# A change to a kernel

A Trainium2 kernel in raw Bass. Each change is traced through the code before it is run; then its result is given, and at the end why.

## The inputs

From the reference program:

~~~python
kernel_name = 'mk_seq_preln_d2_jaxref_r8_4417a1'
~~~

The reference program's inputs, by name, type and shape:

~~~text
L0_attn_x: float32 [2, 1024, 128]
L0_attn_ln1_g: float32 [2, 128]
L0_attn_ln1_b: float32 [2, 128]
L0_attn_ln2_g: float32 [2, 128]
L0_attn_ln2_b: float32 [2, 128]
L0_attn_wq: float32 [2, 128, 128]
L0_attn_bq: float32 [2, 128]
L0_attn_wk: float32 [2, 128, 128]
L0_attn_bk: float32 [2, 128]
L0_attn_wv: float32 [2, 128, 128]
L0_attn_bv: float32 [2, 128]
L0_attn_wo: float32 [2, 128, 128]
L0_attn_w1: float32 [2, 128, 512]
L0_attn_b1: float32 [2, 512]
L0_attn_w2: float32 [2, 512, 128]
L0_ffn_wqkv: float32 [2, 128, 1536]
L0_ffn_q_scale: float32 [2, 64]
L0_ffn_k_scale: float32 [2, 64]
L0_ffn_wo: float32 [2, 512, 128]
L0_ffn_ln_g: float32 [2, 128]
L0_ffn_ln_b: float32 [2, 128]
L0_ffn_w1: float32 [2, 128, 682]
L0_ffn_b1: float32 [2, 682]
L0_ffn_w2: float32 [2, 341, 128]
L0_ffn_b2: float32 [2, 128]
L1_attn_qkv_w: float32 [128, 384]
L1_attn_qkv_b: float32 [384]
L1_attn_rq_w: float32 [128, 32]
L1_attn_rq_b: float32 [32]
L1_attn_rkv_w: float32 [128, 64]
L1_attn_rkv_b: float32 [64]
L1_attn_rout_w: float32 [32, 128]
L1_attn_rout_b: float32 [128]
L1_attn_out_w: float32 [128, 128]
L1_attn_out_b: float32 [128]
L1_attn_gl_w: float32 [8, 1]
L1_attn_gr_w: float32 [8, 1]
L1_ffn_Wr: float32 [128, 64]
L1_ffn_br: float32 [64]
L1_ffn_Wup: float32 [64, 128, 32]
L1_ffn_bup: float32 [64, 32]
L1_ffn_Wgate: float32 [64, 128, 32]
L1_ffn_bgate: float32 [64, 32]
L1_ffn_Wdown: float32 [64, 32, 128]
L1_ffn_bdown: float32 [64, 128]
~~~

## The kernel

This version passes the check below. Parts that the changes do not touch are left out, as marked.

~~~python
from collections import namedtuple
from contextlib import ExitStack
import numpy as np
import concourse.bass as bass
from concourse import mybir
P = 128
T = 2048
SEQ = 1024
NB = T // SEQ
NT = T // P
TPS = SEQ // P
CH = 512
NCH = T // CH
# ... lines 14 to 19 left out
POOL = SEQ // LAT
E = 64
EH = 32
GROUP = 64
NGRP = T // GROUP
BUDGET = NGRP * 16
EBLK = E * EH // P
# ... lines 27 to 36 left out
def build(nc, a, out):
    ctx = ExitStack()
    with ctx, nc.allow_non_contiguous_dma(reason="biases as columns, one element per partition"):
        uses = {}
        def sb(name, shape, dt=F32, stack=ctx):
            uses[name] = uses.get(name, 0) + 1
            return stack.enter_context(nc.sbuf_tensor(name if uses[name] == 1 else f"{name}_{uses[name]}", shape, dt))
        groups = {}
        def sems(phase, names, stack=ctx):
            if (phase, stack) not in groups:
                groups[phase, stack] = [stack.enter_context(nc.semaphore(f"{phase}_{n}")) for n in names.split()]
# ... lines 48 to 57 left out
            def step(ins):
                count[0] += 1
                ins.then_inc(sem, 1)
                eng.wait_ge(sem, base + count[0])
            return step
        psb = ctx.enter_context(nc.psum_tensor("psb", [P, 8, CH], F32))
        X = sb("X", [P, T])
        H = sb("H", [P, T])
        XL = sb("XL", [P, T])
# ... lines 67 to 74 left out
        bank = [psb[:, i, :] for i in range(8)]
        def cs(c):
            return slice(c * CH, (c + 1) * CH)
# ... lines 78 to 80 left out
        def layer_norm(tag, src, dst, gain=None, bias=None, loads=None, shift=False, add=None, shifted=None, then=None, squares=None, twice=None, armed=None):
# ... lines 82 to 84 left out
            with ExitStack() as st:
# ... lines 86 to 109 left out
                with nc.Block() as block:
                    if loads is not None:
                        @block.sync
                        def _(sp):
                            sp.wait_ge(loaded, loads(sp, loaded))
                    if then is not None:
                        @block.sync
                        def _(sp):
                            then.fetch(sp)
                        if then.side is not None:
                            @block.gpsimd
                            def _(pool):
# ... lines 122 to 126 left out
                    def _(pe):
                        def deviate(c):
                            if add is not None:
                                pe.wait_ge(moved, c + 1)
                            if shift:
                                o = 1 if c * CH % SEQ == 0 else 0
                                pe.matmul(bank[c], centres[0][:], src[:, cs(c)], start=True, stop=False)
                                last = pe.matmul(psb[:, c, o:CH], centres[1][:], src[:, c * CH + o - 1:(c + 1) * CH - 1], start=False, stop=True)
# ... lines 135 to 176 left out
                    def _(act):
# ... lines 178 to 210 left out
                    if shifted is not None:
                        @block.gpsimd
                        def _(pool):
# ... lines 214 to 217 left out
                    def _(dve):
# ... lines 219 to 258 left out
        def project_add(tag, weights, sources, dst):
            g = summed, added = sems("project", "summed added")
            with nc.Block() as block:
                @block.tensor
                def _(pe):
                    for c in range(NCH):
                        for j, w in enumerate(weights):
# ... lines 266 to 268 left out
                def _(dve):
# ... lines 270 to 273 left out
        def full_attention(tag, QH, QL, KH, KL, V, scale, result, bias, loads):
            KB = SEQ // P
            units = [(n, h) for n in range(NT) for h in range(2)]
            NU = len(units)
# ... lines 278 to 280 left out
            with ExitStack() as st:
                pr = sb(f"{tag}_pr", [P, NP, SEQ], stack=st)
# ... lines 283 to 295 left out
                with nc.Block() as block:
                    @block.sync
                    def _(sp):
                        sp.wait_ge(loaded, loads(sp, loaded))
                    @block.gpsimd
                    def _(pool):
                        for u in range(NU):
# ... lines 303 to 305 left out
                            pool.tensor_tensor(p, p, rs[:, u % 2:u % 2 + 1].broadcast_to([P, SEQ]), ALU.mult).then_inc(scaled, 1)
                    @block.tensor
                    def _(pe):
                        def scores(u):
# ... lines 310 to 313 left out
                            for i, (q, k) in enumerate(((QH, KH), (QH, KL), (QL, KH))):
                                for a2 in range(2):
                                    r = slice(64 * a2, 64 * a2 + 64)
                                    keys = slice(b * SEQ + a2 * CH, b * SEQ + (a2 + 1) * CH)
# ... lines 318 to 354 left out
                    def _(dve):
# ... lines 356 to 392 left out
                    def _(act):
# ... lines 394 to 408 left out
                        for u in range(NU):
                            if u + 2 < NU:
# ... lines 411 to 413 left out
        def window_attention(tag, Q, K, V, VS, masks, prs, pt, scale, weights, dst, first):
            HW = SEQ // 2 // 64
# ... lines 416 to 420 left out
            with ExitStack() as st:
# ... lines 422 to 425 left out
                def first_token(n):
                    b, half, j = groups[n]
                    return b * SEQ + half * CH
                def sview(n):
                    return psb[:, 2 * (n % 2):2 * (n % 2) + 2, :].rearrange("p a (w n) -> p (a w) n", n=P)
                with nc.Block() as block:
                    @block.sync
                    def _(sp):
                        first.fetch(sp)
                    @block.gpsimd
                    def _(pool):
# ... lines 437 to 443 left out
                    def _(pe):
# ... lines 445 to 464 left out
                        def turn(n):
                            pe.wait_ge(scaled, n + 1)
                            for a2, kept in enumerate((kept_a, kept_v)):
# ... lines 468 to 486 left out
                        def project(c):
                            pe.wait_ge(exped, NG - 1 + c // 2)
                            pe.wait_ge(normed, 4 * c + 4)
                            for j, w in enumerate(weights):
# ... lines 491 to 506 left out
                    def _(dve):
# ... lines 508 to 524 left out
                        def put(n):
# ... lines 526 to 528 left out
                            dve.tensor_copy(Q[:, j, t:t + CH], bank[6 + n % 2]).then_inc(normed, 1)
# ... lines 530 to 550 left out
                    def _(act):
# ... lines 552 to 573 left out
        def local_maxima(tag, Q, KM, masks, ends, first, MT):
            NG = 2 * NT
            g = scored, maxed, split, turned, moved, cleared = sems("maxima", "scored maxed split turned moved cleared")
            with ExitStack() as st:
# ... lines 578 to 585 left out
                with nc.Block() as block:
                    @block.tensor
                    def _(pe):
# ... lines 589 to 635 left out
                    def _(dve):
# ... lines 637 to 649 left out
                    def _(pool):
# ... lines 651 to 664 left out
        def local_attention(tag, K, QM, VM, MT, masks, minus, ident2, halves, scale, result, bias, acc, ahead, tail):
            NG = 2 * NT
            NP = 2
            g = scored, exped, mixed, cleared, added, parted, joined, swapped, biased, inverted, normed, pooled = sems(
                "local", "scored exped mixed cleared added parted joined swapped biased inverted normed pooled")
            with ExitStack() as st:
# ... lines 671 to 677 left out
                with nc.Block() as block:
                    @block.gpsimd
                    def _(pool):
                        pool.memset(acc, 0.0).then_inc(cleared, 1)
                        for n in range(NT):
# ... lines 683 to 686 left out
                            for i in range(2):
                                if n or i:
                                    pool.wait_ge(joined, 2 * n + i)
# ... lines 690 to 693 left out
                                pool.tensor_tensor(j[:, i, :], m[:, 0, :], m[:, 1, :], ALU.add).then_inc(joined, 1)
                        tail.side(pool)
                    @block.tensor
                    def _(pe):
# ... lines 698 to 746 left out
                    def _(act):
# ... lines 748 to 756 left out
                    def _(dve):
# ... lines 758 to 765 left out
                        def norm(n):
                            own, total = (both[:, n % 2, i, :] for i in range(2))
                            dve.wait_ge(joined, 2 * n + 2)
# ... lines 769 to 799 left out
        mask = sb("F_mask", [P, 2, CH], BF16, stack=fst)
# ... lines 801 to 813 left out
        def hidden_weights(l):
# ... lines 815 to 819 left out
            for i in range(2):
                for j, (o, m) in enumerate(FFN_BLOCKS):
# ... lines 822 to 824 left out
        def rope_tables(pool, sem):
            for i in range(2):
# ... lines 827 to 830 left out
                for lo, hi in ((0, 32), (32, 0)):
                    last = pool.tensor_tensor(f[:, 1, :, lo:lo + 32], r[:, 1, :, lo:lo + 32],
                                              s[:, hi:hi + 32].unsqueeze(1).broadcast_to([P, TPS, 32]), ALU.mult)
# ... lines 834 to 836 left out
        def shift_upper(act, src, dst, c):
            o = c * CH + (1 if c * CH % SEQ == 0 else 0)
            act.activation(dst[P // 2:P, o:(c + 1) * CH], src[P // 2:P, o - 1:(c + 1) * CH - 1], ACT.Copy)
        HEADS, DH = 2, 64
        with ExitStack() as st:
# ... lines 842 to 849 left out
            rot = sb("A_rot", [P, SEQ], stack=st)
# ... lines 851 to 867 left out
            with ExitStack() as st:
                xtok = sb("xtok", [P, NT, P], stack=st)
                with nc.Block() as block:
                    @block.sync
                    def _(sp):
# ... lines 873 to 876 left out
                    def _(dve):
# ... lines 878 to 893 left out
                    def _(pe):
# ... lines 895 to 900 left out
            for l in range(LAYERS):
                with ExitStack() as sa:
# ... lines 903 to 911 left out
                    with ExitStack() as sc:
                        qf = sb("A_qf", [P, 2, CH], stack=sc)
                        kf = sb("A_kf", [P, 2, CH], stack=sc)
                        def fetch(sp):
                            sp.wait_ge(loaded, issue(sp, loaded, ffn_weights(l)))
                        def multiply(pe, ready, distribute, again=None):
                            for c in range(NCH):
                                pe.wait_ge(ready, c + 1)
                                for h in range(HEADS):
# ... lines 921 to 923 left out
                                    pe.matmul(bank[h], wq[:, h, :, :].rearrange("p i d -> p (i d)"), XL[:, cs(c)], start=True, stop=True).then_inc(q_rdy, 1)
# ... lines 925 to 928 left out
                                    pe.matmul(bank[2 + h], wk[:, h, :, :].rearrange("p i d -> p (i d)"), XL[:, cs(c)], start=True, stop=True).then_inc(k_rdy, 1)
# ... lines 930 to 935 left out
                                for j in range(4):
                                    last = pe.matmul(psb[:, 4 + c, j * P:(j + 1) * P], XL[:, (4 * c + j) * P:(4 * c + j + 1) * P],
# ... lines 938 to 942 left out
                        def combine(dve, scale):
# ... lines 944 to 947 left out
                            for c in range(NCH):
                                o = (c * CH) % SEQ
                                for h in range(HEADS):
# ... lines 951 to 955 left out
                                    dve.scalar_tensor_tensor(out=qf[:, h, :], in0=bank[h], scalar=bq[:, h:h + 1],
                                                             in1=rot[:, o:o + CH], op0=ALU.add, op1=ALU.mult).then_inc(q_out, 1)
                                    dve.wait_ge(k_rdy, n + 1)
                                    dve.scalar_tensor_tensor(out=kf[:, h, :], in0=bank[2 + h], scalar=bk[:, h:h + 1],
                                                             in1=rot[:, o:o + CH], op0=ALU.add, op1=ALU.mult).then_inc(k_out, 1)
# ... lines 961 to 992 left out
                        if l == 0:
                            layer_norm("n1", X, XL, g1[:, 0:1], b1n[:, 0:1], then=stage, twice=H, armed=armed)
                        else:
                            layer_norm("n1", H, XL, g1[:, 0:1], b1n[:, 0:1], then=stage)
# ... lines 997 to 1001 left out
                with ExitStack() as sa:
                    sg = sb("A_sg", [P, 2, CH], stack=sa)
                    hb = sb("A_hb", [P, 2, CH], stack=sa)
# ... lines 1005 to 1009 left out
                    def multiply(pe, ready, distribute):
# ... lines 1011 to 1015 left out
                        for u in range(4 * NCH):
# ... lines 1017 to 1021 left out
                            pe.matmul(bank[u % 4], w1[:, j * P:(j + 1) * P], XL[:, cs(c)], start=True, stop=True).then_inc(hid_rdy, 1)
# ... lines 1023 to 1056 left out
                    layer_norm("n2", H, XL, g2[:, 0:1], b2n[:, 0:1],
# ... lines 1058 to 1063 left out
        with ExitStack() as st:
            layer_norm("n3", X, H, add=H, shifted=XL)
            for l in range(LAYERS):
                with ExitStack() as sa:
# ... lines 1068 to 1074 left out
                    with ExitStack() as sc:
                        hs = XL
# ... lines 1077 to 1092 left out
                        def side(pool):
# ... lines 1094 to 1106 left out
                            with pool.Fori(1, HT) as i:
                                for o in range(2):
                                    finish(2 * i + o, o, False)
                        def multiply(pe, scores):
# ... lines 1111 to 1133 left out
                            with pe.Fori(2, HT) as i:
# ... lines 1135 to 1146 left out
                        def combine(dve):
                            def rope(n, o, first):
# ... lines 1149 to 1157 left out
                                def factor(s, lo, w):
                                    return tab[:, :, s, ds(t * DH + lo, w)].unsqueeze(2).broadcast_to([P, 2, HEADS, w])
# ... lines 1160 to 1170 left out
                            with dve.Fori(1, HT) as i:
                                for o in range(2):
                                    rope(2 * i + o, o, False)
                        def activate(act, exp):
# ... lines 1175 to 1197 left out
                            with act.Fori(2, HT - 1) as i:
# ... lines 1199 to 1207 left out
                        window_attention("F2", QT, KT, V, VS, mask, [u.rearrange("p (w n) -> p w n", n=P) for u in (XL[:, 0:2 * CH], XL[:, 2 * CH:T])]
# ... lines 1209 to 1215 left out
                if not more:
                    VM = sb("G_V", [P, NT, 4 * (P + GH)], stack=gst)
                    MT = sb("G_MT", [P, NB, SEQ + P], BF16, stack=gst)
# ... lines 1219 to 1231 left out
                    LO = sb("G_LO4", [P, CH], stack=gst)
# ... lines 1233 to 1250 left out
                with ExitStack() as sa:
                    gl = sb("F_gl", [P, 2, CH], stack=sa)
                    hb = sb("F_hb", [P, 2, CH], stack=sa)
                    NJ = len(FFN_BLOCKS)
                    NU = NCH * NJ
# ... lines 1256 to 1261 left out
                    def side(pool):
# ... lines 1263 to 1265 left out
                        for c in range(NCH):
                            pool.wait_ge(added, c + 1)
                            shift_lower(pool, H, XL, c)
                    def clean(pool):
# ... lines 1270 to 1275 left out
                        pool.memset(MT[:, :, SEQ:SEQ + P], 0.0)
                    def multiply(pe, ready, distribute):
# ... lines 1278 to 1282 left out
                        for u in range(NU):
# ... lines 1284 to 1289 left out
                            pe.matmul(psb[0:m, 2 * (u % 2), :], F_w1[:, FFN_HID + o:FFN_HID + o + m], XL[:, cs(c)], start=True, stop=True).then_inc(g_rdy, 1)
                            pe.matmul(psb[0:m, 2 * (u % 2) + 1, :], F_w1[:, o:o + m], XL[:, cs(c)], start=True, stop=True).then_inc(a_rdy, 1)
# ... lines 1292 to 1295 left out
                        down(NU - 1)
                        if more:
                            for _ in range(10):
                                pe.matmul(psb[:, 0, 0:P], centre[:], ident[:], start=True, stop=True)
                    def activate(act, finish):
                        finish(0)
                        act.activation(warm[:], eps[:, 0:1], ACT.Gelu)
                        for u in range(NU):
# ... lines 1304 to 1311 left out
                            if more and u > NJ and u % NJ == 2:
                                act.wait_ge(added, u // NJ)
                                shift_upper(act, H, XL, u // NJ - 1)
                        if more:
                            act.wait_ge(added, NCH)
                            shift_upper(act, H, XL, NCH - 1)
                    def combine(dve, scale):
                        def add(c):
# ... lines 1320 to 1322 left out
                            if more and c % 2 == 0:
                                dve.memset(XL[P // 2:P, c * CH:c * CH + 1], 0.0)
                        scale(2)
                        for u in range(NU):
# ... lines 1327 to 1339 left out
                    layer_norm("n4", H, XL, lg[:, 0:1], lb[:, 0:1], shift=True,
# ... lines 1341 to 1345 left out
        with ExitStack() as st:
            with ExitStack() as sa:
# ... lines 1348 to 1352 left out
                KM = sb("G_K", [P, 4, NB, P + SEQ], stack=sk)
# ... lines 1354 to 1360 left out
                def multiply(pe, ready, distribute):
                    for c in range(NCH):
                        o = 3 * (c % 2)
                        pe.wait_ge(ready, c + 1)
                        for i, out_ in enumerate((q_out, k_out)):
                            if c >= 2:
                                pe.wait_ge(out_, c - 1)
                            pe.matmul(bank[o + i], wqkv[:, i * P:(i + 1) * P], XL[:, cs(c)], start=True, stop=True).then_inc(qk_rdy, 1)
# ... lines 1369 to 1374 left out
                        for j in range(4):
                            last = pe.matmul(psb[:, o + 2, j * P:(j + 1) * P], XL[:, (4 * c + j) * P:(4 * c + j + 1) * P],
                                             wqkv[:, 2 * P:3 * P], start=True, stop=True)
                        last.then_inc(v_rdy, 1)
                def combine(dve, scale):
                    scale(2)
                    scale(3)
                    for c in range(NCH):
                        b, x = divmod(c * CH, SEQ)
# ... lines 1384 to 1387 left out
                        for h in range(4):
                            last = dve.tensor_scalar(KM[:, h, b, P + x:P + x + CH], KN[:, cs(c)], rows[:, h:h + 1], None, ALU.mult)
# ... lines 1390 to 1405 left out
                layer_norm("n5", X, XL, add=H, squares=H, then=Stage(g, fetch, pads, multiply, activate, combine))
                def average(dve, pooled):
                    step = chain(dve, pooled)
                    y = XL[:, :].rearrange("p (b l o) -> p b l o", b=NB, o=POOL)
# ... lines 1410 to 1424 left out
                rq = sb("G_rq", [P, CH], stack=sa)
# ... lines 1426 to 1431 left out
                mt = sb("G_lmt", [P, CH], BF16, stack=sa)
                inv = sb("G_linv", [P, CH], stack=sa)
# ... lines 1434 to 1440 left out
                HC = CH // 2
# ... lines 1442 to 1449 left out
                def multiply(pe, pooled, summed, closed):
                    pe.wait_ge(pooled, 3)
                    pe.wait_ge(summed, 2 * NT - 2)
                    for c in range(NCH):
                        last = pe.matmul(psb[lane(c), 4, :], wrq[:], XL[:, cs(c)], start=True, stop=True, tile_position=(0, LD * c), skip_group_check=True)
# ... lines 1455 to 1510 left out
                    for f in range(2):
                        pe.wait_ge(exped, f + 1)
                        for o in range(2):
                            for i in range(2):
                                for c in range(NCH):
                                    w = own[:, o, :] if i else rvz[:, c // 2, o, :]
                                    last = pe.matmul(psb[lane(c), f, part(i)], w, pr[:, o, c * CH + f * HC:c * CH + (f + 1) * HC], start=(o == 0 and i == 0), stop=(o == 1),
# ... lines 1518 to 1543 left out
                    for i, c in enumerate(ORDER):
# ... lines 1545 to 1548 left out
                def activate(act):
# ... lines 1550 to 1565 left out
                    for i, c in enumerate(ORDER):
# ... lines 1567 to 1583 left out
                def combine(dve, close):
# ... lines 1585 to 1596 left out
                    for b in range(NB):
                        last = dve.memset(LT[:, b * SEQ:b * SEQ + 1], 0.0)
# ... lines 1599 to 1650 left out
        PAIRS = EBLK // 2
        with ExitStack() as st:
            wr = sb("M_wr", [P, E], stack=st)
            br = sb("M_br", [P, E], stack=st)
# ... lines 1655 to 1673 left out
                    sp.dma_start(d, s).then_inc(sem, 16)
                return 16 * len(parts)
            layer_norm("n6", X, XL, loads=lambda sp, sem: issue(
                sp, sem, [(wr[:], a["L1_ffn_Wr"]), (br[:], a["L1_ffn_br"].rearrange("(o e) -> o e", o=1).broadcast_to([P, E])),
                          (qi[:], a["c_ranks"].rearrange("p (o n) -> p o n", o=2)), (tri[:], a["c_before"])] + up_weights(0, 0) + up_weights(1, 1)))
            hall = sb("M_hall", [P, EBLK * T], stack=st)
            SAB = sb("M_SAB", [P, 2, SEQ], stack=st)
            FSF = SAB[0:E, :, :].rearrange("p a n -> p (a n)")
            FS2 = sb("M_FS2", [P, T], F32R, stack=st)
            g = (loaded, load0, load1, load2, up_rdy, gate_rdy, silu, built, logit, soft, shifted, exped, scored, turned, kept,
                 compared, summed, spread, less, tied, counted, rstep, folded, chosen, split, rest, copied, joined, xturned, xkept,
                 down0, down1, picked, fs_rdy, hid, down_n, totalled, inverted, normed, closed, stored) = sems(
                "M0", "loaded load0 load1 load2 up_rdy gate_rdy silu built logit soft shifted exped scored turned kept "
                "compared summed spread less tied counted rstep folded chosen split rest copied joined xturned xkept "
                "down0 down1 picked fs_rdy hid down_n totalled inverted normed closed stored", st)
            load = (load0, load1, load2)
            down_load = (down0, down1)
            half_steps, p = [], 1
            while p < SEQ:
                k = p
                while k:
                    half_steps.append((p, k))
                    k //= 2
                p *= 2
            NHS = len(half_steps)
            full_steps, k = [], SEQ // 2
            while k >= GROUP:
                full_steps.append(k)
                k //= 2
# ... lines 1703 to 1714 stand in the diff
                    return lo, hi, to[:, :, :, 0], to[:, :, :, 1]
                to = to.rearrange("p (m a n) -> p m a n", a=2, n=n)
                return lo, hi, to[:, :, 0, :], to[:, :, 1, :]
            NL = 4
            NU = EBLK * NCH
            DURING, AFTER = 6, 4
            TAIL = DURING + AFTER
            SLOTS = 10
            pair_bank = [2 + 2 * (u % 3) if u < NU - TAIL else 0 for u in range(NU)]
            ahead = [max([v for v in range(u) if pair_bank[v] == pair_bank[u]], default=None) for u in range(NU)]
            with ExitStack() as sa, nc.Block() as block:
                ST = sb("M_ST", [P, SEQ], stack=sa)
                FAB = sb("M_FAB", [P, 3, SEQ], stack=sa)
                raw_gates = sb("M_gates", [P, SLOTS - NCH, CH], stack=sa)
                lg = FAB[:, 2, :].rearrange("p (t h e) -> p t h e", h=2, e=E)
                lows = [SAB[:, 0, i * CH:(i + 1) * CH] for i in range(2)]
                highs = [bank[i] for i in range(2)]
                sign = sb("M_sign", [P, 1], stack=sa)
                Gb = psb[:, 4:8, :].rearrange("p a n -> p (a n)")
                less_b = SAB[:, :, :].rearrange("p a n -> p (a n)").bitcast(BF16).rearrange("p (a n) -> p a n", a=2)
                tied_b = sb("M_tied", [P, 2, P], BF16, stack=sa)
                onesb = sb("M_onesb", [P, 1], BF16, stack=sa)
                onesf = sb("M_onesf", [P, 1], stack=sa)
                fold, carry = centres
                selr = sb("M_selr", [P, 2, P], F32R, stack=sa)
                hb = raw_gates[:, 0:2, :]
                m1 = sb("M_m1", [P, NT], stack=sa)
                G = sb("M_G", [P, NT], stack=sa)
                Gm = sb("M_Gm", [P, NT], stack=sa)
# ... lines 1744 to 1747 left out
                def hall_of(u):
                    b, c = divmod(u, NCH)
                    return hall[:, b * T + c * CH:b * T + (c + 1) * CH]
                def gate_of(u):
                    k = u % SLOTS
                    return H[:, cs(k)] if k < NCH else raw_gates[:, k - NCH, :]
                @block.sync
                def _(sp):
                    issue(sp, load[2], up_weights(2, 2))
                    issue(sp, loaded, [(bd[0:E, :], a["L1_ffn_bdown"]), (bd[E:P, :], a["L1_ffn_bdown"])] + down_weights(0, 0) + down_weights(1, 1))
# ... lines 1758 to 1761 left out
                    with sp.Fori(1, PAIRS) as i:
# ... lines 1763 to 1774 left out
                def _(pe):
                    def unit(u):
# ... lines 1777 to 1784 left out
                        pe.matmul(bank[k], wu[:, b % 3, :], XL[:, cs(c)], start=True, stop=True).then_inc(up_rdy, 1)
                        if ahead[u] is not None:
                            pe.wait_ge(copied, ahead[u] + 1)
                        pe.matmul(bank[k + 1], wg[:, b % 3, :], XL[:, cs(c)], start=True, stop=True).then_inc(gate_rdy, 1)
                    for h in range(2):
                        for t in range(TPS):
                            last = pe.matmul(psb[:, h, t * E:(t + 1) * E], XL[:, (h * TPS + t) * P:(h * TPS + t + 1) * P], wr[:], start=True, stop=True)
# ... lines 1792 to 1799 left out
                    for u in range(2, NU - TAIL):
                        unit(u)
                    pe.wait_ge(copied, NU - TAIL)
# ... lines 1803 to 1805 left out
                            last = pe.transpose(Gb[:, n * P:(n + 1) * P], Gc[:, n:n + 1].broadcast_to([P, P]), ident[:])
                        last.then_inc(spread, 1)
                    for i, m in enumerate(reversed(range(NT))):
                        pe.wait_ge(less, i + 1)
                        for n in range(m + 1, NT):
                            pe.matmul(psb[:, 3, n:n + 1], less_b[:, m % 2, n * P:(n + 1) * P], onesb[:], start=False, stop=False,
                                      skip_group_check=True)
                        pe.wait_ge(tied, i + 1)
                        pe.matmul(psb[:, 3, m:m + 1], tied_b[:, m % 2, :], onesb[:], start=(i == 0), stop=(i == NT - 1),
                                  skip_group_check=True).then_inc(counted, 1)
                        if 1 <= i <= NCH:
                            c = i - 1
                            if c:
                                pe.wait_ge(xkept, c)
                            for j in range(4):
                                t = 4 * c + j
                                last = pe.transpose(psb[:, 2, j * P:(j + 1) * P], X[:, t * P:(t + 1) * P], ident[:])
                            last.then_inc(xturned, 1)
                        if 7 <= i < 7 + DURING:
                            unit(NU - TAIL + i - 7)
                    pe.wait_ge(xkept, NCH)
                    pe.wait_ge(built, 6)
                    pe.wait_ge(rstep, 3)
                    pe.matmul(psb[:, 2, 0:1], fold[:], need[:, 0:1], start=True, stop=True).then_inc(folded, 1)
                    pe.wait_ge(rstep, 7)
                    pe.matmul(psb[:, 2, 2:3], fold[:], need[:, 3:4], start=True, stop=True).then_inc(folded, 1)
                    unit(NU - AFTER)
                    pe.wait_ge(rstep, 10)
                    pe.matmul(psb[:, 2, 4:5], fold[:], need[:, 5:6], start=True, stop=False)
# ... lines 1835 to 1840 stand in the diff
                    def down(u, c, o):
                        pe.wait_ge(hid, u + 1)
                        for j in range(4):
                            last = pe.matmul(psb[:, 4 + c, j * P:(j + 1) * P], hb[:, c % 2, j * P:(j + 1) * P], wd[:, o, :],
                                             start=False, stop=True, skip_group_check=True)
                        last.then_inc(down_n, 1)
                    def pair(i, first):
                        for o in range(2):
                            for c in range(NCH):
                                u = (2 * i + o) * NCH + c
                                if c == 0:
                                    pe.wait_ge(picked, 2 * i + o + 1)
                                if first and o == 0:
                                    pe.wait_ge(rest, c + 1)
                                if not (first and o == 0 and c < 2):
                                    pe.wait_ge(hid, u - 1)
                                select(u, c, o)
                                if first and u == 1:
                                    base()
                                if c:
                                    down(u - 1, c - 1, o)
                                elif not (first and o == 0):
                                    down(u - 1, NCH - 1, 1 - o)
                                if c == 0 and not first:
                                    pe.wait_ge(down_load[o], i * 2 * 16)
                    def base():
                        pe.wait_ge(loaded, 16 * 6)
                        pe.wait_ge(xkept, NCH)
                        for t in range(NT):
# ... lines 1870 to 1877 left out
                    pair(0, True)
                    with pe.Fori(1, PAIRS) as i:
                        pair(i, False)
                    down(EBLK * NCH - 1, NCH - 1, 1)
                @block.scalar
                def _(act):
                    def unit(u):
                        b, c = divmod(u, NCH)
                        act.wait_ge(up_rdy, u + 1)
                        act.activation(hall[:, b * T + c * CH:b * T + (c + 1) * CH], bank[pair_bank[u]], ACT.Silu, bias=bu[:, b % 3:b % 3 + 1]).then_inc(silu, 1)
                        act.wait_ge(gate_rdy, u + 1)
                        if u >= SLOTS:
                            act.wait_ge(joined, u - SLOTS + 1)
# ... lines 1891 to 1898 left out
                    for u in range(2, NU - TAIL):
# ... lines 1900 to 1903 left out
                    for u in range(NU - TAIL, NU - AFTER):
                        unit(u)
                    act.wait_ge(built, 6)
                    act.activation(ones2[:], onesf[:, 0:1].broadcast_to([P, 2]), ACT.Copy)
                    act.wait_ge(loaded, 16 * 6)
                    for o in range(2):
                        act.activation(selr[:, o, :], sel[:, o, :], ACT.Copy).then_inc(picked, 1)
                    for u in range(NU - AFTER, NU):
                        unit(u)
                    for c in range(NCH):
                        act.wait_ge(chosen, c // 2 + 1)
                        act.activation(FS2[0:E, cs(c)], FSF[:, cs(c)], ACT.Copy).then_inc(split, 1)
                    with act.Fori(1, PAIRS) as i:
                        for o in range(2):
                            act.wait_ge(down_load[o], i * 2 * 16)
                            act.wait_ge(fs_rdy, (2 * i + o - 1) * NCH)
                            act.activation(selr[:, o, :], sel[:, o, :], ACT.Copy).then_inc(picked, 1)
                    act.wait_ge(joined, NU)
                    act.wait_ge(inverted, 2)
                    act.wait_ge(down_n, EBLK * NCH - NCH + 1)
                    for t in range(4):
                        act.activation(H[:, t * P:(t + 1) * P], psb[:, 4, t * P:(t + 1) * P], ACT.Identity,
                                       scale=rden[:, 2 * t:2 * t + 1]).then_inc(inverted, 1)
                @block.gpsimd
                def _(pool):
                    pool.memset(onesf[:], 1.0)
                    pool.memset(onesb[:], 1.0)
                    step = chain(pool, built)
                    step(pool.memset(carry[:], 0.0))
                    for r in range(2):
                        rows = slice(r * E, (r + 1) * E)
                        for h in range(2):
                            step(pool.tensor_copy(fold[rows, h * E:(h + 1) * E], ident[rows, rows]))
# ... lines 1937 to 1942 stand in the diff
                    pool.wait_ge(inverted, 6)
                    pool.tensor_tensor(H[:, cs(0)], H[:, cs(0)], X[:, cs(0)], ALU.add).then_inc(closed, 1)
                @block.vector
                def _(dve):
                    for h in range(2):
                        dve.memset(sign[h * E:(h + 1) * E, :], 1.0 - 2.0 * h)
                    halves = [lg[:, :, h, :] for h in range(2)]
                    tops = [m1[:, h * TPS:(h + 1) * TPS] for h in range(2)]
                    spreads = [t.unsqueeze(2).broadcast_to([P, TPS, E]) for t in tops]
                    step = chain(dve, soft)
                    for h in range(2):
                        dve.wait_ge(logit, h + 1)
                        step(dve.tensor_tensor(halves[h], psb[:, h, :].rearrange("p (t e) -> p t e", e=E),
                                               br[:, :].unsqueeze(1).broadcast_to([P, TPS, E]), ALU.add))
                        step(dve.tensor_reduce(tops[h], halves[h], AX, ALU.max))
                        dve.tensor_tensor(halves[h], halves[h], spreads[h], ALU.subtract).then_inc(shifted, 1)
                    for h in range(2):
                        dve.wait_ge(exped, h + 1)
                        step(dve.tensor_reduce(tops[h], halves[h], AX, ALU.add))
                        step(dve.reciprocal(tops[h], tops[h]))
                        if h == 0:
                            dve.tensor_tensor(halves[h], halves[h], spreads[h], ALU.mult).then_inc(scored, 1)
                        else:
                            dve.scalar_tensor_tensor(out=halves[h], in0=halves[h], scalar=-1.0, in1=spreads[h], op0=ALU.mult, op1=ALU.mult).then_inc(scored, 1)
                    dve.wait_ge(turned, 1)
                    dve.tensor_copy(lows[0], bank[1]).then_inc(compared, 1)
                    dve.wait_ge(compared, 1)
# ... lines 1970 to 1977 stand in the diff
                    dve.wait_ge(compared, 4 * LAST + 1)
                    runs = SAB[:, 1, :]
                    order = runs.rearrange("p (m a) -> p m a", a=2)
                    dve.tensor_tensor(order[:, :, 0], lows[LAST % 2], highs[LAST % 2], ALU.max).then_inc(compared, 1)
# ... lines 1982 to 1996 stand in the diff
                        for o in range(2):
                            last = dve.tensor_copy(Gc[o * E:(o + 1) * E, h * TPS:(h + 1) * TPS],
                                                   G[h * E:(h + 1) * E, :].rearrange("p (m o) -> p m o", o=2)[:, :, o])
                    last.then_inc(summed, 1)
                    dve.tensor_reduce(Gm[:], ranked, AX, ALU.min)
                    dve.wait_ge(built, 6)
                    for i, m in enumerate(reversed(range(NT))):
                        if i % 4 == 0:
                            dve.wait_ge(spread, i // 4 + 1)
                        if i >= 2:
                            dve.wait_ge(counted, i - 1)
                        s = Gc[:, m:m + 1]
                        dve.tensor_scalar(less_b[:, m % 2, m * P:T], Gb[:, m * P:T], s, None, ALU.is_le, ALU.add, accum_out=fewer[:, m:m + 1]).then_inc(less, 1)
                        dve.scalar_tensor_tensor(out=tied_b[:, m % 2, :], in0=Gb[:, m * P:(m + 1) * P], scalar=s, in1=tri[:],
                                                 op0=ALU.is_equal, op1=ALU.mult).then_inc(tied, 1)
                    dve.wait_ge(less, NT)
                    dve.wait_ge(counted, NT)
                    step = chain(dve, rstep)
                    w1, w2, w3 = (FAB[:, i, :] for i in range(3))
                    step(dve.tensor_tensor(picks[:], psb[:, 3, 0:NT], fewer[:], ALU.subtract))
                    step(dve.tensor_tensor(picks[:], picks[:], qi[:, 1, :], ALU.is_lt))
                    step(dve.tensor_reduce(need[:, 0:1], picks[:], AX, ALU.add))
                    dve.wait_ge(folded, 1)
                    step(dve.tensor_copy(need[:, 1:2], psb[:, 2, 0:1]))
                    step(dve.scalar_tensor_tensor(out=picks[:], in0=qi[:, 0, :], scalar=need[:, 1:2], in1=Gm[:], op0=ALU.is_equal, op1=ALU.mult))
                    step(dve.tensor_scalar(need[:, 2:3], need[:, 1:2], 0.0, BIG, ALU.is_equal, ALU.mult))
                    step(dve.tensor_reduce(need[:, 3:4], picks[:], AX, ALU.add))
                    dve.wait_ge(folded, 2)
                    step(dve.tensor_tensor(need[:, 4:5], need[:, 2:3], psb[:, 2, 2:3], ALU.add))
                    dve.wait_ge(kept, 1)
                    step(dve.tensor_scalar(w2, ST[:, :], need[:, 4:5], None, ALU.is_equal, ALU.add, accum_out=need[:, 6:7]))
                    step(dve.tensor_scalar(w1, ST[:, :], need[:, 4:5], None, ALU.is_gt, ALU.add, accum_out=need[:, 5:6]))
                    step(dve.tensor_tensor_scan(w3, onesf[:, 0:1].broadcast_to([P, SEQ]), w2, 0.0, ALU.mult, ALU.add))
                    dve.wait_ge(folded, 3)
                    step(dve.scalar_tensor_tensor(out=need[:, 0:1], in0=need[:, 1:2], scalar=float(GROUP), in1=psb[:, 2, 4:5],
                                                  op0=ALU.mult, op1=ALU.subtract))
                    step(dve.scalar_tensor_tensor(out=w3, in0=w3, scalar=need[:, 0:1], in1=w2, op0=ALU.is_le, op1=ALU.mult))
                    step(dve.tensor_tensor(w1, w1, w3, ALU.add))
                    for h in range(2):
                        r = slice(h * E, (h + 1) * E)
                        dve.tensor_tensor(FSF[:, h * SEQ:(h + 1) * SEQ], w1[r, :], ST[r, :], ALU.mult).then_inc(chosen, 1)
                    for c in range(NCH):
                        dve.wait_ge(split, c + 1)
                        if c % 2 == 0:
                            dve.wait_ge(chosen, c // 2 + 1)
                        dve.tensor_tensor(FS2[E:P, cs(c)], FSF[:, cs(c)], FS2[0:E, cs(c)], ALU.subtract).then_inc(rest, 1)
                    def pair(i, first):
                        for o in range(2):
                            for c in range(NCH):
                                u = (2 * i + o) * NCH + c
                                dve.wait_ge(fs_rdy, u + 1)
                                if not (first and o == 0 and c < 2):
                                    dve.wait_ge(down_n, u - 1)
                                dve.tensor_tensor(hb[:, c % 2, :], hall[:, ds((2 * i + o) * T + c * CH, CH)], bank[c % 2],
                                                  ALU.mult).then_inc(hid, 1)
                                if first and u == 3:
                                    dve.wait_ge(totalled, 1)
# ... lines 2054 to 2063 stand in the diff
                    for t in range(4, NT):
                        if t % 4 == 0:
                            dve.wait_ge(down_n, EBLK * NCH - NCH + t // 4 + 1)
                        dve.scalar_tensor_tensor(out=H[:, t * P:(t + 1) * P], in0=psb[:, 4 + t // 4, t % 4 * P:(t % 4 + 1) * P],
                                                 scalar=rden[:, 2 * t:2 * t + 1], in1=X[:, t * P:(t + 1) * P],
                                                 op0=ALU.mult, op1=ALU.add).then_inc(normed, 1)
def constants():
    f = np.float32
    c = {"c_ident": np.eye(P, dtype=f)}
    freqs = (f(2.0) ** np.linspace(0.0, np.log2(10.0 / 2.0), 16).astype(f)).astype(f)
    coords = (1.0 + np.arange(SEQ)).astype(f)
    rad = ((coords[:, None] * freqs).astype(f) * f(np.pi)).astype(f)
    first, second = np.tile(np.cos(rad), (1, 2)), np.tile(np.sin(rad), (1, 2))
    rot = np.ones((SEQ, 64), f)
    rot[:, :32] = second + first * np.where(np.arange(32) % 2 == 0, f(-1), f(1))
    c["c_rot"] = np.ascontiguousarray(np.tile(rot, (1, 2)).T)
    half = np.arange(0, 64, 2).astype(f)
    inv = (f(1.0) / (f(10000.0) ** (half / f(64)))).astype(f)
    t = np.arange(SEQ).astype(f)
    fr = t[:, None] * inv[None, :]
    fr = np.concatenate([fr, fr], -1)
    base = ((half + f(0.4 * 64)) / f(1.4 * 64)).astype(f)
    sc = (base[None, :] ** ((t - SEQ // 2) / f(32))[:, None]).astype(f)
    sc = np.concatenate([sc, sc], -1)
    sgn = np.where(np.arange(64) < 32, f(-1), f(1))
    tabs = [np.cos(fr) * sc, np.sin(fr) * sc * sgn, np.cos(fr) / sc, np.sin(fr) / sc * sgn]
    c["c_xpos"] = np.ascontiguousarray(np.stack([x.reshape(TPS, P, 64).transpose(1, 0, 2).reshape(P, TPS * 64) for x in tabs], 1)
                                       .reshape(P, 4 * TPS * 64).astype(f))
    i = np.arange(P)[:, None]
    q = i % 64
# ... lines 2094 to 2113 left out
    parts += [np.where((g < 8) & (l >= 8 * t + g), f(NEG), f(0)) for t in range(TPS) for _ in range(2)]
# ... lines 2115 to 2118 left out
    c["c_select"] = np.tile((np.arange(E)[:, None] == np.arange(E * EH)[None, :] // EH).astype(f), (2, 1))
    c["c_before"] = (np.arange(P)[:, None] < np.arange(P)[None, :]).astype(f)
    i, m = np.arange(P)[:, None], np.arange(NT)[None, :]
    c["c_ranks"] = np.concatenate([NT * (i // E) + m + 1, BUDGET - P * (NT - m) + 0 * i], 1).astype(f)
# ... lines 2123 to 2146 left out
~~~

## The check

Each version is built for the chip and then run in the instruction-level simulator with its race detector on. The run must end, and the outputs must be finite and agree with the reference within bounds. A version can fail by a data race, a semaphore race, a deadlock, NaN or inf, wrong values, a read of memory that it has not written, or a refusal by the build. The simulator fills memory that was never written with NaN and refuses most reads of bytes that still belong to an earlier tile. The race detector takes semaphore waits and drains, with what follows from them, as order. Queue order serves between TensorE's matmuls and transposes, except in the row-tile case below; on another engine it does not order a compute instruction's write after an earlier compute instruction's read, whatever the distance. It also counts as data races, when nothing orders them, two engines on one PSUM bank and 32-partition quadrant, reads included; two matmuls from different row tiles of one tiling mode into one bank and quadrant; and two Pool instructions in which different Q7 cores both read or both write the same 16 partitions, the cores being counted from each operand's start partition. A wait on an engine's compute instruction covers its earlier compute instructions. Most reads of SBUF or PSUM bytes last written under another tensor's name are refused, padding included.

## Change 1, to the kernel above

~~~diff
--- before.py
+++ after.py
@@ -1703,12 +1703,13 @@
             def views(buf, k):
                 v = buf.rearrange("p (m o k) -> p m o k", o=2, k=k)
                 return v[:, :, 0, :], v[:, :, 1, :]
-            def step_views(i, low, high, next_low, next_high, c):
+            def next_bit(i):
                 p, k = half_steps[i]
-                n = half_steps[i + 1][0] // 2 if k == 1 else k // 2
+                return half_steps[i + 1][0] // 2 if k == 1 else k // 2
+            def step_views(k, n, mirror, low, high, next_low, next_high, c):
                 lo = low.rearrange("p (m c n) -> p m c n", c=2, n=n)[:, :, c, :]
                 hi = high.rearrange("p (m c n) -> p m c n", c=2, n=n)
-                hi = hi[:, :, 1 - c, ::-1] if k == p and k > 2 else hi[:, :, 1 - c, :] if k == p and k > 1 else hi[:, :, c, :]
+                hi = hi[:, :, c, :] if not mirror else hi[:, :, 1 - c, ::-1] if n > 1 else hi[:, :, 1 - c, :]
                 to = (next_low, next_high)[c]
                 if k == 1:
                     to = to.rearrange("p (m n a) -> p m n a", a=2, n=n)
@@ -1835,6 +1836,8 @@
                     pe.matmul(psb[:, 2, 4:5], carry[:], need[:, 6:7], start=False, stop=True).then_inc(folded, 1)
                     for u in range(NU - AFTER + 1, NU):
                         unit(u)
+                    for _ in range(3):
+                        pe.matmul(bank[3], fold[:], XL[:, 0:CH], start=True, stop=True)
                     pe.wait_ge(copied, NU)
                     def select(u, c, o):
                         pe.matmul(bank[c % 2], selr[:, o, :], FS2[:, cs(c)], start=True, stop=True).then_inc(fs_rdy, 1)
@@ -1937,6 +1940,8 @@
                     pool.tensor_copy(carry[0:E, E:P], ident[0:E, 0:E]).then_inc(built, 1)
                     for u in range(NU):
                         pool.wait_ge(copied, u + 1)
+                        if u == NU - AFTER:
+                            pool.wait_ge(chosen, 2)
                         pool.tensor_tensor(hall_of(u), hall_of(u), gate_of(u), ALU.mult).then_inc(joined, 1)
                     pool.wait_ge(joined, NU)
                     pool.wait_ge(xkept, 1)
@@ -1970,8 +1975,9 @@
                     for i in range(NHS - 1):
                         if i:
                             dve.wait_ge(compared, 4 * i + 1)
+                        p, k = half_steps[i]
                         for c in range(2):
-                            lo, hi, dlo, dhi = step_views(i, lows[i % 2], highs[i % 2], lows[1 - i % 2], highs[1 - i % 2], c)
+                            lo, hi, dlo, dhi = step_views(k, next_bit(i), k == p and k > 1, lows[i % 2], highs[i % 2], lows[1 - i % 2], highs[1 - i % 2], c)
                             dve.tensor_tensor(dlo, lo, hi, ALU.max).then_inc(compared, 1)
                             dve.tensor_tensor(dhi, lo, hi, ALU.min).then_inc(compared, 1)
                     LAST = NHS - 1
@@ -1982,15 +1988,24 @@
                     dve.tensor_tensor(order[:, :, 1], lows[LAST % 2], highs[LAST % 2], ALU.min).then_inc(compared, 1)
                     step = chain(dve, compared, 4 * LAST + 3)
                     dve.wait_ge(compared, 4 * LAST + 3)
-                    step(dve.tensor_scalar(FAB[0:E, 0, :], runs[E:P, :], -1.0, None, ALU.mult))
-                    dve.tensor_tensor(FAB[0:E, 1, :], runs[0:E, :], FAB[0:E, 0, :], ALU.max)
-                    step(dve.tensor_tensor(FAB[E:P, 1, :], runs[0:E, :], FAB[0:E, 0, :], ALU.min))
-                    for i, k in enumerate(full_steps):
-                        lo, hi = views(FAB[:, 1 - i % 2, :], k)
-                        dlo, dhi = views(FAB[:, i % 2, :], k)
-                        dve.tensor_tensor(dlo, lo, hi, ALU.max)
-                        step(dve.tensor_tensor(dhi, lo, hi, ALU.min))
-                    ranked = FAB[:, 1 - len(full_steps) % 2, :].rearrange("p (q n) -> p q n", n=GROUP)
+                    step(dve.tensor_scalar(psb[0:E, 0:2, :].rearrange("p a n -> p (a n)"), runs[E:P, :], -1.0, None, ALU.mult))
+                    merged = [FAB[:, 0, 0:CH], FAB[:, 0, CH:SEQ]]
+                    for h, to in enumerate((merged[0], highs[0])):
+                        dve.tensor_tensor(to[0:E, :], runs[0:E, cs(h)], psb[0:E, h, :], ALU.max)
+                        step(dve.tensor_tensor(to[E:P, :], runs[0:E, cs(h)], psb[0:E, h, :], ALU.min))
+                    for i, k in enumerate(full_steps[:-1]):
+                        for c in range(2):
+                            lo, hi, dlo, dhi = step_views(k, k // 2, False, merged[i % 2], highs[i % 2], merged[1 - i % 2], highs[1 - i % 2], c)
+                            dve.tensor_tensor(dlo, lo, hi, ALU.max)
+                            last = dve.tensor_tensor(dhi, lo, hi, ALU.min)
+                        step(last)
+                    i = len(full_steps) - 1
+                    k = full_steps[-1]
+                    whole = FAB[:, 1, :].rearrange("p (m o k) -> p m o k", o=2, k=k)
+                    lo, hi = (v.rearrange("p (m k) -> p m k", k=k) for v in (merged[i % 2], highs[i % 2]))
+                    dve.tensor_tensor(whole[:, :, 0, :], lo, hi, ALU.max)
+                    step(dve.tensor_tensor(whole[:, :, 1, :], lo, hi, ALU.min))
+                    ranked = FAB[:, 1, :].rearrange("p (q n) -> p q n", n=GROUP)
                     dve.tensor_reduce(G[:], ranked, AX, ALU.add).then_inc(summed, 1)
                     dve.wait_ge(summed, 1)
                     for h in range(2):
@@ -2054,10 +2069,11 @@
                                     dve.tensor_scalar(rden[:], psb[:, 2, 0:2 * NT], 1e-6, None, ALU.add).then_inc(inverted, 1)
                                     dve.wait_ge(inverted, 1)
                                     dve.reciprocal(rden[:], rden[:]).then_inc(inverted, 1)
-                    dve.wait_ge(joined, NU - SLOTS + 2)
+                    dve.wait_ge(joined, NU - AFTER)
                     pair(0, True)
+                    pair(1, False)
                     dve.wait_ge(joined, NU)
-                    with dve.Fori(1, PAIRS) as i:
+                    with dve.Fori(2, PAIRS) as i:
                         pair(i, False)
                     dve.wait_ge(inverted, 2)
                     dve.wait_ge(xkept, NCH)
~~~

### Trace

1. Hunks in order.
 - `step_views` now takes `k, n, mirror`; `next_bit(i)` supplies `n`.
 - PE gains three matmuls of `fold` and `XL[:, 0:CH]` into bank 3, before `wait_ge(copied, NU)`.
 - Pool waits `chosen` 2 at u = NU-AFTER.
 - The half sort calls the new `step_views`.
 - The full merge now alternates between `merged` (two halves of `FAB[:, 0]`) and `highs` (banks 0 and 1), ending in `FAB[:, 1]`.
 - DVE waits `joined` NU-AFTER before `pair(0)`, runs `pair(1, False)` unrolled, and starts its Fori at 2.

2. Constants: EBLK = 64*32/128 = 16, NCH = 4, NU = 64, PAIRS = 8, SLOTS = 10, TAIL = 10, AFTER = 4. `half_steps` has p = 1..512, so 1+2+...+10 = 55 entries and LAST = 54. `full_steps` = 512, 256, 128, 64.

3. Is the half sort unchanged? The old rule reversed for k == p, k > 2; took 1-c unreversed for k == p == 2; else took c. New: mirror is k == p and k > 1. With k = 4, n = 2 > 1, reversed. With k = 2, n = 1, plain 1-c. With k = 1, mirror is False and n is the next p halved, as before. The three cases coincide.

4. First merge write: `psb[0:E, 0:2, :]` takes `-runs[E:P]`, 1024 fp32 over banks 0 and 1. The latest earlier users of these banks are the `order` ops, which read `highs[54 % 2]` = bank 0. They bring `compared` to 4*54+3 = 219, and `dve.wait_ge(compared, 4 * LAST + 3)` covers both. The output is fp32, so the PSUM write rule (4-byte dtype) holds, and `runs` is in SBUF.

5. The h loop. h=0 writes `FAB[:, 0, 0:512]` from `runs[0:E, 0:512]` and bank 0; h=1 writes `highs[0]`, which is bank 0 itself. Does h=1 overwrite what h=0 still reads? The h=0 min op is inside `step`, whose wait also covers the max op before it. h=1 reads only bank 1. Each op has one PSUM input, as the Trainium skill's PSUM page demands (a second would be read as zeros).

6. Both partition halves of `merged[0]` and bank 0 are written: `to[0:E]` and `to[E:P]`. No byte is left unwritten before the first exchange.

7. Index algebra. Step k=512: low holds positions with bit 512 = 0. n=256, m=1; c picks bit 256. The destination is "(m a n)" with a as bit 512. Shapes [P,1,256] on all sides. k=256, n=128: low is ordered bit 512, then the low 8 bits, so "(m c n)" has m=2 for bit 512 and c for bit 128; the destination is m=2, a = bit 256. k=128, n=64: m=4, the same pattern. The last, k=64: i=3 reads `merged[1]`, `highs[1]`; trips i=0,1,2 wrote indices 1, 0, 1, so index 1 is current. `whole` is [P,8,2,64] and lo is [P,8,64]; natural order is restored. The old `ranked` was `FAB[:, 1 - 4 % 2]` = `FAB[:, 1]`, the same place. Values agree.

8. Ordering inside a trip: c=0 writes `merged[1-i%2]`, c=1 writes `highs[1-i%2]`, and reads come from the other index. `step(last)` increments on the fourth op and waits, covering the other three. The first trip overwrites bank 1, which h=1 read before its own `step`. The final exchange ends in a `step` before `tensor_reduce`. Same-engine dependences are closed by semaphores.

9. `compared` now gets 7 chain steps (1+2+3+1) against 6. Every printed wait on it belongs to DVE, and `chain` counts by itself. Left-out PE and Activation lines could wait on it; none is printed.

10. Who else touches banks 0 and 1 during the longer DVE use? Units below NU-TAIL = 54 use pair banks 2, 4, 6, that is banks 2 to 7. Units from 54 use bank 0, but PE issues the first at i=7 after `wait_ge(less, i + 1)`. `less` comes from DVE behind `wait_ge(summed, 1)`, past the merge. The router's transposes and the writer of `ST` are left out. Whether those use banks 0 and 1 during the merge cannot be read; the half sort occupied both banks earlier without any `kept` wait. No conflict follows from printed lines.

11. PE's dummies write bank 3. Gate copies from it are closed by `pe.wait_ge(copied, NU - TAIL)`. DVE's read `psb[:, 3, 0:NT]` is rstep 1, and PE has passed `wait_ge(rstep, 10)`. Later, `select` uses banks 0 and 1, `down` banks 4 to 7, and totals are read from bank 2. `fold` is fully built (`built` 6 waited), `XL` was written by n6, and `centres[0]` multiplies fp32 sources elsewhere. start=True with stop=True leaves no group open there. Harmless.

12. Pool's new wait: is there a cycle? `chosen` needs `folded` 3, which needs PE's `unit(60)` and rstep 10. Unit 60's banks come back through `silu` and `copied`, from Activation, whose `unit(60)` waits `joined` 60-10+1 = 51. Pool reaches 60 before stopping. Activation's unit 63 needs `joined` 54. Its waits for `loaded` and `built` do not depend on `chosen`. DVE waits no `joined` before `chosen`. Pool then resumes and reaches 64.

13. DVE waits `joined` 60 before `pair(0)`; Pool gives 60 after unit 59 without `chosen`, and DVE has already issued `chosen`. `hb` is `raw_gates[:, 0:2]`, slots 4 and 5; their last users are u=54 and 55, so 56 suffices and 60 is stronger. Units 60 to 63 use slots 0 to 3, in `H`, not `hb`.

14. `pair(1, False)` reads hall units 8 to 15, all joined by 60. Pool still may write units 60 to 63 in `hall`, disjoint. Its waits are `fs_rdy` u+1 and `down_n` u-1, the same as the loop's first trip; PE's `Fori(1, PAIRS)` trip 1 supplies `fs_rdy` 9 to 16. Fori(2, 8) reads units 16 to 63 behind `wait_ge(joined, NU)`. `ds` with a plain integer is already used by `pair(0, True)`. PE and Activation do not wait on `joined` in their pair loops; after them Activation waits `joined` NU, which Pool reaches on its own.

15. Weighing: no fault was met. The riskiest new access is the merge's use of bank 0 as both the negated operand and `highs[0]`, closed by the `step` on the h=0 min. Extended occupation of banks 0 and 1 against left-out lines is the residual doubt. The forecast is a pass.

Verdict before the run: it passes the check (chance of passing: 87 in 100).

### Result

The version passed the check. It also gave the right result on a Trainium2 chip.

## Why change 1 passed

A near version failed with a data race:

~~~text
RaceCondition: Single-core race (core 0)
WRITE(psb) without proper synchronization with prior op READ(psb) which is DVE instruction #1335, but this WRITE is only synchronized with DVE instructions through #1333.
Prior Instruction I-15521 : DVE TensorTensor out=[dt.float32@M_FAB_set+196608:[[3072, 64], [1, 512]]] in=[dt.float32@M_SAB_set+1024:[[2048, 64], [1, 512]], dt.float32@psb_set:[[4096, 64], [1, 512]]] op=AluOpType.min 
Current Instruction I-15522 : DVE TensorTensor out=[dt.float32@psb_set:[[4096, 64], [1, 512]]] in=[dt.float32@M_SAB_set+1536:[[2048, 64], [1, 512]], dt.float32@psb_set+512:[[4096, 64], [1, 512]]] op=AluOpType.max 
~~~

From that version to this one:

~~~diff
--- before.py
+++ after.py
@@ -1993,6 +1993,5 @@
                     for h, to in enumerate((merged[0], highs[0])):
                         dve.tensor_tensor(to[0:E, :], runs[0:E, cs(h)], psb[0:E, h, :], ALU.max)
-                        last = dve.tensor_tensor(to[E:P, :], runs[0:E, cs(h)], psb[0:E, h, :], ALU.min)
-                    step(last)
+                        step(dve.tensor_tensor(to[E:P, :], runs[0:E, cs(h)], psb[0:E, h, :], ALU.min))
                     for i, k in enumerate(full_steps[:-1]):
                         for c in range(2):
~~~

The weakest place is bank 0, which holds the negated half for h=0 and is also `highs[0]`, the h=1 destination. The h=0 `max` and `min` read `psb[0:E, 0, :]`; the h=1 `max` then writes `to[0:E, :]`, the same bytes. What orders them is `step(dve.tensor_tensor(to[E:P, :], ..., ALU.min))` inside the h loop: it increments `compared` on the h=0 `min` and makes DVE wait, and that wait covers the `max` before it.

The near version had a single `step(last)` after both trips. Its message names exactly this pair. DVE #1335, the `min`, reads psb at offset 0 and `M_SAB_set+1024` and writes `M_FAB_set+196608`, which is partition 64 times 3072. The current instruction writes psb at offset 0 while reading `psb_set+512` (bank 1) and `M_SAB_set+1536`. Synchronization reached only #1333, which by program order is the stepped negation.

The deciding rule comes from the check: off TensorE, queue order does not order a compute instruction's write after an earlier compute instruction's read. The Trainium skill's VectorE page measures same-engine read-after-write hazards and states nothing for this direction.

The later exchanges write index `1 - i % 2` while reading `i % 2`, and each trip ends in `step(last)`. The new `chosen` wait makes no cycle: Pool has reached `joined` 60, and Activation's last unit needs only 54.

The trace in hindsight. The forecast was right. Step 5 decided it: it asked whether h=1 overwrites what h=0 still reads and closed that with the in-loop `step`, the very line that the near version lacked. Recounted: 55 half steps, `compared` 219 before the merge, 7 chain steps against 6, `joined` needs of 51 and 54, slots 4 and 5 last used by units 54 and 55. Steps 9 and 10 leaned on left-out lines for other waiters on `compared` and other users of banks 0 and 1; the passing simulator run settles those for the checker. The correct chip run agrees but does not by itself prove the order.

To carry over. When a VectorE rewrite makes a buffer both a source of one loop trip and the destination of the next, check that a semaphore wait or an explicit drain stands between the trips, since one wait after the loop does not order the later write after the earlier read.
